# A change to a kernel

A Trainium2 kernel in raw Bass. Each change is traced through the code before it is run; then its result is given, and at the end why.

## The inputs

From the reference program:

~~~python
kernel_name = 'mk_seq_preln_d1_jaxref_r4_6e9f82'
~~~

The reference program's inputs, by name, type and shape:

~~~text
L0_attn_u: float32 [4, 2048, 256]
L0_attn_W_in: float32 [1024, 256]
L0_attn_b_in: float32 [1024]
L0_attn_W_x: float32 [48, 512]
L0_attn_b_x: float32 [48]
L0_attn_W_dt: float32 [512, 16]
L0_attn_b_dt: float32 [512]
L0_attn_A_log: float32 [512, 16]
L0_attn_D: float32 [512]
L0_attn_W_out: float32 [256, 512]
L0_attn_b_out: float32 [256]
L0_ffn_Wg: float32 [4, 256]
L0_ffn_bg: float32 [4]
L0_ffn_Wi: float32 [1024, 256]
L0_ffn_Wo: float32 [256, 1024]
L0_ffn_A: float32 [4, 4, 256]
L0_ffn_B: float32 [4, 1024, 4]
~~~

## The kernel

This version passes the check below. Parts that the changes do not touch are left out, as marked.

~~~python
from contextlib import ExitStack
import concourse.bass as bass
from concourse import mybir
F32 = mybir.dt.float32
F32R = mybir.dt.float32r
ALU = mybir.AluOpType
ACT = mybir.ActivationFunctionType
AX = mybir.AxisListType.X
P = 128
BATCH, SEQ, D = 4, 2048, 256
DI, NS, RANK = 512, 16, 16
FF, NE, LR = 1024, 4, 4
T = 512
NC = BATCH * SEQ // T
TT = T // P
KD = D // P
M = DI // P
J = P // 32
KG = NS // 4
STEPS = M * KG
UNITS = STEPS * J
NF = FF // P
NP = 2 * TT
EPS = 1e-5
BIG = 1e18
PE_SIDE = [
# ... lines 27 to 43 left out
ACT_SIDE = [
# ... lines 45 to 61 left out
DVE_SIDE = [
# ... lines 63 to 79 left out
POOL_SIDE = [
# ... lines 81 to 97 left out
SP_SIDE = [
# ... lines 99 to 115 left out
BANKS = 3
POOL_STEPS = [s for s in range(STEPS) if s % 3]
V_PAIRS = [(s, h) for s in range(STEPS) for h in range(2) if h == 0 or s not in POOL_STEPS]
BANK_JOBS = "ABCDEFGHIJTK"
LAST_H = 9
LOOP_FROM, LOOP_TO = 2, NC - 2
PHASE = {"pre": 0, "main": 1, "post": 2, "late": 3}
def split_table(table):
    rows = [[[x.strip() for x in part.split(",") if x.strip()] for part in row.split("|")] for row in table]
    return [row + [[]] * (J - len(row)) for row in rows]
SIDE = {"pe": split_table(PE_SIDE), "act": split_table(ACT_SIDE), "dve": split_table(DVE_SIDE),
        "pool": split_table(POOL_SIDE), "sp": split_table(SP_SIDE)}
def bank_jobs():
    return [x for row in SIDE["pe"] for part in row for x in part if x[0] in BANK_JOBS]
def place(engine, name):
    for s, row in enumerate(SIDE[engine]):
        for j, part in enumerate(row):
            for x in part:
                if x.startswith(name):
                    return J * s + j + UNITS * PHASE[x.split()[1]]
# ... lines 136 to 150 left out
def parts_of(c):
    got = set()
    if 0 <= c < NC:
        got.add("main")
    if c + 1 < NC:
        got.add("pre")
    if 0 <= c - 1 < NC:
        got.add("post")
    if 0 <= c - 2 < NC:
        got.add("late")
    return got
BANK = assign_banks()
AHEAD = {"pre": 1, "main": 0, "post": -1, "late": -2}
PE_PHASE = {x[:2]: x.split()[1] for x in bank_jobs()}
def used(name, c, ahead):
    def count(at):
        n = 0
        for body in range(-1, at + 1):
            for x in bank_jobs():
                if x.split()[1] in parts_of(body) and BANK[x[:2]] == BANK[name]:
                    n += 1
                if body == at and x[:2] == name:
                    break
        return n
    off = ahead - AHEAD[PE_PHASE[name]]
    if isinstance(c, int):
        return count(c + off)
    first, slope = count(LOOP_FROM + off), count(LOOP_FROM + 1 + off) - count(LOOP_FROM + off)
    assert all(count(x + off) == first + (x - LOOP_FROM) * slope for x in range(LOOP_FROM, LOOP_TO))
    return c * slope + (first - LOOP_FROM * slope)
def block_program(nc, u, w_in, b_in, w_x, b_x, w_dt, b_dt, a_log, d_skip, w_out, b_out, w_ga, b_g, w_i, w_o,
                  lora_b, ident_in, nsum_in, tri_in, out):
    with ExitStack() as ctx:
        def sb(name, shape, dt=F32):
            return ctx.enter_context(nc.sbuf_tensor(name, shape, dt))
        def sem(name):
            return ctx.enter_context(nc.semaphore(name))
        bc_dram = nc.dram_tensor("bc_scratch", (2, NS, T), F32, kind="Internal").ap()
        rep_dram = nc.dram_tensor("rep_scratch", (2, M, P, T), F32, kind="Internal").ap()
        w_in_sb = sb("w_in_sb", [P, KD, 2 * DI])
        w_x_sb = sb("w_x_sb", [P, M, P])
        w_dt_st = sb("w_dt_st", [P, DI], F32R)
        w_out_sb = sb("w_out_sb", [P, M, D])
        w_ga_sb = sb("w_ga_sb", [P, KD, NE + NE * LR])
        w_i_sb = sb("w_i_sb", [P, KD, FF])
        w_o_sb = sb("w_o_sb", [P, NF, D])
        lora_st = sb("lora_st", [P, FF], F32R)
        ident = sb("ident", [P, P])
        nsum = sb("nsum", [P, 32])
        tri = sb("tri", [P, TT, NE, NE])
        b_in_sb = sb("b_in_sb", [P, 2 * M])
# ... lines 202 to 213 left out
        dt_st = sb("dt_st", [P, T], F32R)
        z_dt = sb("z_dt", [P, 2, T])
        e_dt = sb("e_dt", [P, 2, T])
        z_gate = [sb(f"z_gate{i}", [P, T]) for i in range(2)]
        e_gate = sb("e_gate", [P, T])
        gated = [sb(f"gated{i}", [P, M, T]) for i in range(2)]
        b_rep = sb("b_rep", [P, KG, T])
        c_rep = sb("c_rep", [P, KG, T])
        dt_rep = [sb(f"dt_rep{i}", [P, J, T]) for i in range(2)]
        dx_rep = [sb(f"dx_rep{i}", [P, J, T]) for i in range(2)]
# ... lines 224 to 251 left out
        eq = sb("eq", [P, TT, NE, NE])
        sel = sb("sel", [P, 2, TT, NE])
        change = sb("change", [P, TT, NE])
        own2 = sb("own2", [P, TT, NE])
        wgt = [sb(f"wgt{i}", [P, 2, TT]) for i in range(2)]
        pk = sb("pk", [P, TT, 2, 2, 2, NE * LR])
        decay = ctx.enter_context(nc.psum_tensor("decay", [P, J, T], F32))
        y_ps = ctx.enter_context(nc.psum_tensor("y_ps", [P, T], F32))
        banks = [ctx.enter_context(nc.psum_tensor(f"bank{i}", [P, 512], F32)) for i in range(BANKS)]
        filled = [sem(f"filled{i}") for i in range(BANKS)]
        freed = [sem(f"freed{i}") for i in range(BANKS)]
        (w_first, w_later, zeroed, a_ready, raw_rounded, weights_split, xin_loaded, ln1_part, ln1_root, ln1_newton, xn_ready,
         dt_hi, exp_dt, log_dt, delta_ready, dx_ready, bc_stored, rep_stored, ln1_var, ln2_var, ln1_halved,
         ln2_halved) = (sem(n) for n in (
            "w_first", "w_later", "zeroed", "a_ready", "raw_rounded", "weights_split", "xin_loaded", "ln1_part", "ln1_root",
            "ln1_newton", "xn_ready", "dt_hi", "exp_dt", "log_dt", "delta_ready", "dx_ready",
            "bc_stored", "rep_stored", "ln1_var", "ln2_var", "ln1_halved", "ln2_halved"))
        rep_loaded = [sem(f"rep_loaded{i}") for i in range(2)]
        b_loaded = [sem(f"b_loaded{k}") for k in range(KG)]
        c_loaded = [sem(f"c_loaded{k}") for k in range(KG)]
        (decay_ready, input_ready, scan_done, state_kept, prod_vector, prod_pool, nsum_done, y_read, gated_ready,
         exp_z, clamp_z, log_z, sig_ready, silu_ready) = (sem(n) for n in (
            "decay_ready", "input_ready", "scan_done", "state_kept", "prod_vector", "prod_pool", "nsum_done", "y_read",
            "gated_ready", "exp_z", "clamp_z", "log_z", "sig_ready", "silu_ready"))
        (xr_loaded, ln2_part, ln2_root, ln2_newton, x2_ready, router, router_exp, r1_ready,
         z2_ready) = (sem(n) for n in (
            "xr_loaded", "ln2_part", "ln2_root", "ln2_newton", "x2_ready", "router", "router_exp",
            "r1_ready", "z2_ready"))
        sp_turn, dve_turn, last_sums = sem("sp_turn"), sem("dve_turn"), sem("last_sums")
        mask_step, second_step, weight_step = sem("mask_step"), sem("second_step"), sem("weight_step")
        weights_ready = sem("weights_ready")
        NEWTON_STEPS = 5
        def vector_products(c, s, h):
            return len(V_PAIRS) * c + V_PAIRS.index((s, h)) + 1
        def pool_products(c, s):
            return len(POOL_STEPS) * c + POOL_STEPS.index(s) + 1
        out_stored = [sem(f"out_stored{t}") for t in range(TT)]
        block = ctx.enter_context(nc.Block())
        def at_least(eng, s, value):
            if not (isinstance(value, int) and value <= 0):
                eng.wait_ge(s, value)
        def chunk_of(c, when):
            return c + AHEAD[when]
        def is_last(q):
            return isinstance(q, int) and q == NC - 1
        def odd_of(par, when):
            return (par + {"pre": 1, "main": 0, "post": 1, "late": 0}[when]) % 2
        def wait_filled(eng, name, c, when):
            eng.wait_ge(filled[BANK[name]], used(name, c, AHEAD[when]))
            return banks[BANK[name]], freed[BANK[name]]
        def wait_read(eng, c, when, letter, numbers, own=None):
            latest = {}
            for place_, job in enumerate(bank_jobs()):
                if job[0] == letter and int(job[1]) in numbers:
                    at = (-AHEAD[job.split()[1]], place_)
                    latest[BANK[job[:2]]] = max(latest.get(BANK[job[:2]], ((-9, 0), "")), (at, job[:2]))
            for b, (_, name) in latest.items():
                if b != own:
                    eng.wait_ge(freed[b], used(name, c, AHEAD[when]))
        def sweep(eng, body):
            for c in (-1, 0, 1):
                body(c, c % BATCH, parts_of(c))
            with eng.Fori(0, (NC - 4) // BATCH) as turn:
                for off in range(BATCH):
                    body(turn * BATCH + (2 + off), (2 + off) % BATCH, parts_of(2))
            for c in (NC - 2, NC - 1, NC, NC + 1):
                body(c, c % BATCH, parts_of(c))
        def side(engine, s, j, parts):
            for job in SIDE[engine][s][j]:
                if job.split()[1] in parts:
                    yield job[0], int(job[1]), job.split()[1], job
# ... lines 323 to 329 left out
        def wait_first(eng):
            eng.wait_ge(w_first, 16 * len(first_loads))
        def wait_later(eng):
            eng.wait_ge(w_later, 16 * len(later_loads))
        @block.sync
        def _(sp):
            sp.dma_start(xin[:], u[0].rearrange("(t p) d -> p t d", p=P)).then_inc(xin_loaded, 16)
            for dst, src in first_loads:
                sp.dma_start(dst, src).then_inc(w_first, 16)
            for dst, src in later_loads:
                sp.dma_start(dst, src).then_inc(w_later, 16)
            def load_rep(c, m):
                for kind, dst in enumerate((dt_rep, dx_rep)):
                    for n in range(4):
                        sp.dma_start(dst[m % 2][32 * n:32 * n + 32, :, :],
                                     rep_dram[kind, m].rearrange("(j d) t -> d j t", j=J)).then_inc(rep_loaded[m % 2], 16)
            def load_bc(which, k):
                dst, s = ((b_rep, b_loaded), (c_rep, c_loaded))[which]
                for n in range(4):
                    sp.dma_start(dst[32 * n:32 * n + 32, k, :],
                                 bc_dram[which, 4 * k + n:4 * k + n + 1, :].to_broadcast([32, T])).then_inc(s[k], 16)
            def waits(*needs):
                for s_, at in needs:
                    at_least(sp, s_, at)
                    if not isinstance(at, int):
                        sp.sem_inc(sp_turn, 1)
            def filled_by(name, c, ahead):
                return filled[BANK[name]], used(name, c, ahead)
            def read_by(name, c, ahead):
                return freed[BANK[name]], used(name, c, ahead)
            def store_rep(c, pair):
                back = [(rep_loaded[i], 256 * c - (128 if pair == 0 else 0)) for i in range(2)]
                waits(*back, (delta_ready, 2 * c + pair + 1), (dx_ready, 2 * c + pair + 1))
                for kind, src in enumerate((e_dt, z_dt)):
                    sp.dma_start(rep_dram[kind, 2 * pair:2 * pair + 2].rearrange("m p t -> p m t"),
                                 src[:]).then_inc(rep_stored, 16)
            def chunk_rows(dram, c):
                return dram[bass.ds(c, 1)]
            def store_out(t, when, job, c, par):
                dst = chunk_rows(out, chunk_of(c, when))
                waits(read_by(f"K{t}", c, AHEAD[when]))
                sp.dma_start(dst[:, t * P:(t + 1) * P, :].rearrange("o p d -> p (o d)"),
                             x1[odd_of(par, when)][:, t, :]).then_inc(out_stored[t], 16)
            def body(c, par, parts):
                def past(m):
                    return (decay_ready, UNITS * c + KG * J * m), (input_ready, STEPS * c + KG * m)
                def multiplied(at, s):
                    if s in POOL_STEPS:
                        return (prod_vector, vector_products(at, s, 0)), (prod_pool, pool_products(at, s))
                    return ((prod_vector, vector_products(at, s, 1)),)
                for s in range(STEPS):
                    m, k = divmod(s, KG)
                    if "main" in parts and s == 0:
                        if "post" in parts:
                            waits(*multiplied(c - 1, STEPS - 1))
                        load_bc(1, KG - 1)
                    if "main" in parts and k == 1 and m + 1 < M:
                        waits(*past(m), (rep_stored, 64 * c + 32 * (2 if m >= 1 else 1)))
                        load_rep(c, m + 1)
                    if "pre" in parts and s == 2 and (not isinstance(c, int) or c + 2 < NC):
                        src = chunk_rows(u, c + 2)
                        waits(filled_by("A1", c, 1))
                        sp.dma_start(xin[:], src.rearrange("o (t p) d -> p (o t) d", p=P)).then_inc(xin_loaded, 16)
                    if "main" in parts and s == 4:
                        store_rep(c, 1)
                    for _, t, when, job in side("sp", s, 0, parts):
                        store_out(t, when, job, c, par)
                    if "pre" in parts and s == 8:
                        back = [(x[kk], 64 * (c + 1)) for kk in range(KG) for x in (b_loaded, c_loaded)]
                        waits(read_by("C0", c, 1), *back)
                        sp.dma_start(bc_dram[0], dbc[16:32, :]).then_inc(bc_stored, 16)
                        sp.dma_start(bc_dram[1], dbc[48:64, :]).then_inc(bc_stored, 16)
                    if "main" in parts and s == 11:
                        src = chunk_rows(u, c)
                        if "post" in parts:
                            waits(filled_by("G1", c, -1))
                        sp.dma_start(xr[:], src.rearrange("o (t p) d -> p (o t) d", p=P)).then_inc(xr_loaded, 16)
                    if "pre" in parts and s == 13:
                        store_rep(c + 1, 0)
                        waits((rep_stored, 64 * (c + 1) + 32), *past(M - 1))
                        load_rep(c + 1, 0)
                    if "pre" in parts and s >= 12:
                        if s == 12:
                            waits((bc_stored, 32 * (c + 2)))
                        waits((input_ready, STEPS * c + s + 1))
                        load_bc(0, s - 12)
                        if s > 12:
                            if "main" in parts:
                                waits(*multiplied(c, s - 1))
                            load_bc(1, s - 13)
            sweep(sp, body)
            for t in range(TT):
                sp.wait_ge(out_stored[t], 16 * NC)
        @block.tensor
        def _(pe):
            wait_first(pe)
            def job_pe(letter, i, when, job, c, par):
                q, odd = chunk_of(c, when), odd_of(par, when)
                if letter == "S":
                    t, half = divmod(i, 2)
# ... lines 430 to 435 left out
                ps = banks[b]
                at_least(pe, freed[b], used(job[:2], c, AHEAD[when]) - 1)
                def needs(other, *numbers):
                    wait_read(pe, c, when, other, numbers, own=b)
                if letter in "AG":
                    pe.wait_ge(xn_ready if letter == "A" else x2_ready, TT * (q + 1))
                    src = xin if letter == "A" else xr
                    for t in range(TT):
# ... lines 444 to 512 left out
            def body(c, par, parts):
                if isinstance(c, int) and c == 0:
                    wait_later(pe)
                    pe.wait_ge(weights_split, 3)
                for s in range(STEPS):
                    for job in side("pe", s, 0, parts):
                        job_pe(*job, c, par)
                    if s >= 2 and "main" in parts:
                        sum_states(c, s - 2)
                    if s < 2 and "post" in parts:
                        sum_states(c - 1, STEPS - 2 + s)
                    for job in side("pe", s, 1, parts):
                        job_pe(*job, c, par)
            sweep(pe, body)
        @block.scalar
        def _(act):
# ... lines 529 to 535 left out
            def job_act(letter, i, when, job, c, par):
                q, odd = chunk_of(c, when), odd_of(par, when)
                big = not isinstance(q, int)
                if letter == "A":
                    ps, free = wait_filled(act, job[:2], c, when)
                    nc.scalar.copy(xn_t[odd][:, i, :], ps[:]).then_inc(free, 1)
                elif letter == "B":
                    at_least(act, y_read, M * (q - 2) + i + 1 if big or q >= 2 else 0)
                    at_least(act, dx_ready, 2 * (q - 1) if big or q >= 2 else 0)
                    ps, free = wait_filled(act, job[:2], c, when)
                    nc.scalar.activation(x_t[odd][:, i, :], ps[:], ACT.Identity, bias=b_in_sb[:, i:i + 1]).then_inc(free, 1)
                elif letter == "C":
                    at_least(act, bc_stored, 32 * q)
                    ps, _ = wait_filled(act, job[:2], c, when)
                    nc.scalar.activation(dbc[:], ps[:], ACT.Identity, bias=b_x_sb[:, 0:1])
                    nc.scalar.activation(dt_st[:], ps[:], ACT.Identity, bias=b_x_sb[:, 0:1]).then_inc(dt_hi, 1)
                elif letter == "D":
                    if i % 2 == 0:
                        at_least(act, rep_stored, 64 * q + 32 * (i // 2))
                    ps, free = wait_filled(act, job[:2], c, when)
                    nc.scalar.activation(z_dt[:, i % 2, :], ps[:], ACT.Relu, bias=b_dt_sb[:, i:i + 1])
                    nc.scalar.activation(e_dt[:, i % 2, :], ps[:], ACT.Abs, bias=b_dt_sb[:, i:i + 1]).then_inc(free, 1)
                elif letter == "L":
                    wait_read(act, c, when, "D", (2 * i, 2 * i + 1))
                    nc.scalar.activation(e_dt[:], e_dt[:], ACT.Exp, scale=-1.0).then_inc(exp_dt, 1)
                elif letter == "M":
                    act.wait_ge(exp_dt, 2 * q + i + 1)
                    nc.scalar.activation(e_dt[:], e_dt[:], ACT.Ln, bias=1.0).then_inc(log_dt, 1)
                elif letter == "E":
                    at_least(act, gated_ready, M * q + i - 1)
                    ps, _ = wait_filled(act, job[:2], c, when)
                    nc.scalar.activation(z_gate[i % 2][:], ps[:], ACT.Identity, bias=b_in_sb[:, M + i:M + i + 1])
                    nc.scalar.activation(ps[:], ps[:], ACT.Exp, scale=-1.0, bias=nb_z[:, i:i + 1]).then_inc(exp_z, 1)
                elif letter == "Z":
                    act.wait_ge(clamp_z, M * q + i + 1)
                    at_least(act, silu_ready, M * q + i)
                    b = BANK[f"E{i}"]
                    nc.scalar.activation(e_gate[:], banks[b][:], ACT.Ln).then_inc(freed[b], 1)
                    wait_read(act, c, when, "E", [i])
                    nc.scalar.activation(e_gate[:], e_gate[:], ACT.Exp, scale=-1.0).then_inc(sig_ready, 1)
                elif letter == "R":
                    ve, rs, var, root = (ve1, rs1, ln1_var, ln1_root) if i == 1 else (ve2, rs2, ln2_var, ln2_root)
                    act.wait_ge(var, q + 1)
                    nc.scalar.activation(rs[:], ve[:], ACT.Ln).then_inc(root, 1)
                    act.wait_ge(root, 2 * q + 1)
                    nc.scalar.activation(rs[:], rs[:], ACT.Exp, scale=-0.5).then_inc(root, 1)
                elif letter in "OQ":
                    src, dst, rs, nt, newton, done = ((xin, xin, rs1, nt1, ln1_newton, xn_ready) if letter == "O"
                                                      else (x1[odd], xr, rs2, nt2, ln2_newton, x2_ready))
                    act.wait_ge(newton, NEWTON_STEPS * (q + 1))
                    nc.scalar.activation(dst[:, i, :], src[:, i, :], ACT.Identity, scale=rs[:, i:i + 1],
# ... lines 587 to 597 left out
                elif letter == "J":
# ... lines 599 to 601 left out
                    if (i >= 2 or not isinstance(q, int) or q >= 1) and BANK[before] != BANK[job[:2]]:
                        act.wait_ge(filled[BANK[before]], used(before, c, AHEAD[when] - (i < 2)))
                    ps, _ = wait_filled(act, job[:2], c, when)
                    nc.scalar.activation(r1[i % 2][:], ps[:], ACT.Relu, scale=wgt[odd][:, 0, i // 2:i // 2 + 1]).then_inc(r1_ready, 1)
# ... lines 606 to 610 left out
                elif letter == "T":
                    product = f"K{(i // 2 - 1) % TT}"
                    if (i >= 2 or not isinstance(q, int) or q >= 1) and BANK[product] != BANK[job[:2]]:
                        act.wait_ge(filled[BANK[product]], used(product, c, AHEAD[when] - (i < 2)))
                    ps, free = wait_filled(act, job[:2], c, when)
                    nc.scalar.copy(r_t[:, 4 * (i % 2):4 * (i % 2) + 4, :].rearrange("p f t -> p (f t)"), ps[:]).then_inc(free, 1)
            def body(c, par, parts):
                for s in range(STEPS):
                    m, k = divmod(s, KG)
                    for j in range(J):
                        if j in (0, 2) and s >= 1 and "main" in parts:
                            keep_state(c, par % BATCH, s - 1, j // 2)
                        if j in (0, 2) and s == 0 and "post" in parts:
                            keep_state(c - 1, (par - 1) % BATCH, STEPS - 1, j // 2)
                        if "main" in parts:
                            if j == 0 and k == 0:
                                act.wait_ge(rep_loaded[m % 2], 256 * c + 128 * (m // 2 + 1))
                            if j in (0, 2):
                                at_least(act, state_kept, 2 * (STEPS * c + s) - 1 + j // 2)
                            nc.scalar.activation(decay[:, j, :], dt_rep[m % 2][:, j, :], ACT.Exp,
                                                 scale=a_sb[:, J * s + j:J * s + j + 1]).then_inc(decay_ready, 1)
                        for job in side("act", s, j, parts):
                            job_act(*job, c, par)
            def keep_state(c, b, s, h):
                js = slice(2 * h, 2 * h + 2)
                if h == 1 and s in POOL_STEPS:
                    act.wait_ge(scan_done, UNITS * c + J * (s + 1))
                    last = hs[s % 4][:, js, T - 1]
                else:
                    act.wait_ge(prod_vector, vector_products(c, s, h))
                    last = decay[:, js, T - 1]
                nc.scalar.copy(state[:, b, J * s + 2 * h:J * s + 2 * h + 2], last).then_inc(state_kept, 1)
            sweep(act, body)
        @block.vector
        def _(dve):
            v = nc.vector
            v.memset(state[:], 0.0)
            for n, value in enumerate((EPS, -0.5, 1.5, -1.0)):
                last = v.memset(consts[:, n], value)
            last.then_inc(zeroed, 1)
            def split_weights(st, raw, done):
                v.tensor_copy(st[:], raw).then_inc(raw_rounded, 1)
                dve.wait_ge(raw_rounded, done)
                for lo in (32, 96):
                    last = v.tensor_tensor(st[lo:lo + 32], raw[lo:lo + 32], st[lo:lo + 32].bitcast(F32), ALU.subtract)
                last.then_inc(weights_split, 1)
            def split_lora(st, raw, done):
                for choice in range(2):
                    half = slice(64 * choice, 64 * choice + 64)
                    last = v.tensor_copy(st[half], raw[half, choice])
                last.then_inc(raw_rounded, 1)
                dve.wait_ge(raw_rounded, done)
                for choice in range(2):
                    rest = slice(64 * choice + 32, 64 * choice + 64)
                    last = v.tensor_tensor(st[rest], raw[rest, choice], st[rest].bitcast(F32), ALU.subtract)
                last.then_inc(weights_split, 1)
            def stats(i, q, src, st, mv, part):
                if i == 0:
                    for t in range(TT):
                        last = v.bn_stats(st[:, t, :], src[:, t, :])
                else:
                    dve.wait_ge(part, 2 * q + 1)
                    dve.sem_inc(dve_turn, 1)
                    for t in range(TT):
                        last = v.bn_aggr(mv[:, t, :], st[:, t, :])
                last.then_inc(part, 1)
            def job_dve(letter, i, when, job, c, par):
                q, odd = chunk_of(c, when), odd_of(par, when)
                if letter == "N":
                    if i == 0:
                        dve.wait_ge(xin_loaded, 16 * (q + 1))
                    stats(i, q, xin, st1, mv1, ln1_part)
                elif letter == "P":
                    if i == 0:
                        wait_read(dve, c, when, "F", range(TT))
                    stats(i, q, x1[odd], st2, mv2, ln2_part)
                elif letter == "C":
                    dve.wait_ge(dt_hi, q + 1)
                    b = BANK[job[:2]]
                    v.scalar_tensor_tensor(out=dt_st[64:128], in0=banks[b][64:128], scalar=b_x_sb[64:128, 0:1],
                                           in1=dt_st[64:128].bitcast(F32), op0=ALU.add,
                                           op1=ALU.subtract).then_inc(freed[b], 1)
                elif letter == "W":
                    dve.wait_ge(exp_z, M * q + i + 1)
                    b = BANK[f"E{i}"]
                    v.tensor_scalar(banks[b][:], banks[b][:], BIG, 1.0, ALU.min, ALU.add).then_inc(clamp_z, 1)
                elif letter == "Y":
                    dve.wait_ge(nsum_done, STEPS * q + KG * (i + 1))
                    v.scalar_tensor_tensor(out=gated[odd][:, i, :], in0=x_t[odd][:, i, :], scalar=d_sb[:, i:i + 1],
                                           in1=y_ps[:], op0=ALU.mult, op1=ALU.add).then_inc(y_read, 1)
                elif letter == "F":
                    if i == 0:
                        dve.wait_ge(xr_loaded, 16 * (q + 1))
                    at_least(dve, out_stored[i], 16 * (q - 1))
                    ps, free = wait_filled(dve, job[:2], c, when)
                    v.tensor_tensor(x1[odd][:, i, :], ps[:, 0:D], xr[:, i, :], ALU.add).then_inc(free, 1)
                elif letter == "K":
                    ps, free = wait_filled(dve, job[:2], c, when)
                    v.tensor_tensor(x1[odd][:, i, :], ps[:, 0:D], x1[odd][:, i, :], ALU.add).then_inc(free, 1)
                elif letter == "H":
# ... lines 711 to 713 left out
            def route(i, c, when, q):
# ... lines 715 to 724 left out
                if i == 0:
                    dve.wait_ge(filled[b], used("H0", c, AHEAD[when]))
                    v.tensor_tensor(lg[:], z[:, :, 0:NE], b_g_sb[:], ALU.add)
                    last = v.tensor_tensor(lgp, z[:, :, 0:NE], b_g_sb[:], ALU.add)
                else:
                    dve.wait_ge(mask_step, LAST_H * q + i)
                if i == 1:
                    v.tensor_reduce(mx[:], lg[:], AX, ALU.max)
# ... lines 733 to 746 left out
                elif i == 6:
                    v.tensor_tensor(own2[:], lgp, sel[:, 1], ALU.mult)
                    v.scalar_tensor_tensor(out=change[:], in0=rank, scalar=1.0, in1=sel[:, 0], op0=ALU.is_equal,
                                           op1=ALU.subtract)
                    last = v.tensor_tensor(msk[:, :, 0], low, sel[:, 0].unsqueeze(3).to_broadcast([P, TT, NE, LR]), ALU.mult)
                elif i == 7:
                    v.tensor_reduce(second, own2[:], AX, ALU.add)
                    last = v.tensor_tensor(msk[:, :, 1], low, change[:].unsqueeze(3).to_broadcast([P, TT, NE, LR]), ALU.mult)
                elif i >= 8:
                    flat = ps[:, 256:384].rearrange("p (t w) -> p t w", w=NE * LR)
                    both = [P, 2 * TT, 2, NE * LR]
                    parts_ = pk[:].rearrange("p t a b c w -> p (t a) b c w")
                    if i == 8:
                        v.tensor_tensor(lm[:, :, NE], second, mx[:], ALU.subtract).then_inc(router, 1)
                        last = v.tensor_copy(parts_[:, :, :, 0].bitcast(F32R), flat.unsqueeze(2).to_broadcast(both))
                    else:
                        last = v.tensor_tensor(parts_[:, :, :, 1], flat.unsqueeze(2).to_broadcast(both), parts_[:, :, :, 0],
                                               ALU.subtract)
                last.then_inc(freed[b] if i == LAST_H else mask_step, 1)
            def weigh_choices(i, q, odd):
                if i == 0:
                    dve.wait_ge(router_exp, q + 1)
                    v.tensor_reduce(sm[:], pexp[:, :, 0:NE], AX, ALU.add).then_inc(weight_step, 1)
                else:
                    dve.wait_ge(weight_step, q + 1)
                    v.reciprocal(wgt[odd][:, 0], sm[:]).then_inc(second_step, 1)
            def times_c(c, s, h):
                if (s, h) not in V_PAIRS:
                    return
                k, js = s % KG, slice(2 * h, 2 * h + 2)
                dve.wait_ge(scan_done, UNITS * c + J * s + 2 * h + 2)
                if s < KG and h == 0:
                    dve.wait_ge(c_loaded[k], 64 * (c + 1))
                v.tensor_tensor(hs[s % 4][:, js, :], decay[:, js, :], c_rep[:, k, :].unsqueeze(1).to_broadcast([P, 2, T]),
                                ALU.mult).then_inc(prod_vector, 1)
            def scan(c, b, s, j):
                if j == 0:
                    dve.wait_ge(input_ready, STEPS * c + s + 1)
                dve.wait_ge(decay_ready, UNITS * c + J * s + j + 1)
                kept = j >= 2 and s in POOL_STEPS
                n = J * s + j
                v.tensor_tensor_scan(hs[s % 4][:, j, :] if kept else decay[:, j, :], decay[:, j, :], hs[s % 4][:, j, :],
                                     state[:, b, n:n + 1], ALU.mult, ALU.add).then_inc(scan_done, 1)
            def body(c, par, parts):
                for s in range(STEPS):
                    if "main" not in parts and "pre" in parts and s == 2:
                        wait_first(dve)
                        split_weights(w_dt_st, hs[1][:, 0, :], 1)
                    for j in range(J):
                        if "main" in parts:
                            scan(c, par % BATCH, s, j)
                            if j == 0 and s >= 1:
                                times_c(c, s - 1, 1)
                            elif j == 2:
                                times_c(c, s, 0)
                        if j == 0 and s == 0 and "post" in parts:
                            times_c(c - 1, STEPS - 1, 1)
                        for job in side("dve", s, j, parts):
                            job_dve(*job, c, par)
                if "main" not in parts and "pre" in parts:
                    wait_later(dve)
                    v.tensor_scalar(ones[:], ident[:], 0.0, 1.0, ALU.mult, ALU.add)
                    split_weights(b_out_st, raw_b_out, 2)
                    split_lora(lora_st, raw_lora, 3)
            sweep(dve, body)
        @block.gpsimd
        def _(pool):
            wait_later(pool)
            def job_pool(letter, i, when, job, c, par):
                q, odd = chunk_of(c, when), odd_of(par, when)
                g = nc.gpsimd
                if letter == "U":
                    pool.wait_ge(delta_ready, 2 * q + i + 1)
                    g.tensor_tensor(z_dt[:], e_dt[:], x_t[odd][:, 2 * i:2 * i + 2, :], ALU.mult).then_inc(dx_ready, 1)
                elif letter == "S":
                    pool.wait_ge(sig_ready, M * q + i + 1)
                    g.tensor_tensor(z_gate[i % 2][:], z_gate[i % 2][:], e_gate[:], ALU.mult).then_inc(silu_ready, 1)
                elif letter == "G":
                    pool.wait_ge(y_read, M * q + i + 1)
                    pool.wait_ge(silu_ready, M * q + i + 1)
                    g.tensor_tensor(gated[odd][:, i, :], gated[odd][:, i, :], z_gate[i % 2][:], ALU.mult).then_inc(gated_ready, 1)
                elif letter == "R" and is_last(q):
                    wait_read(pool, c, when, "J", [i])
                    g.tensor_tensor(r1[i % 2][:], r1[i % 2][:], r2[i % 2][:], ALU.add).then_inc(last_sums, 1)
                elif letter == "A":
                    var, mv, ve, nw, part, halved = ((ln1_var, mv1, ve1, nw1, ln1_part, ln1_halved) if i == 1
                                                     else (ln2_var, mv2, ve2, nw2, ln2_part, ln2_halved))
                    pool.wait_ge(part, 2 * (q + 1))
                    g.tensor_tensor(ve[:], mv[:, :, 1], consts[:, 0], ALU.add).then_inc(var, 1)
                    g.tensor_tensor(nw[:, 4], mv[:, :, 0], consts[:, 3], ALU.mult)
                    pool.wait_ge(var, q + 1)
                    g.tensor_tensor(nw[:, 3], ve[:], consts[:, 1], ALU.mult).then_inc(halved, 1)
                elif letter == "O":
                    rs, nt, nw, root, newton, halved = ((rs1, nt1, nw1, ln1_root, ln1_newton, ln1_halved) if i == 1
                                                        else (rs2, nt2, nw2, ln2_root, ln2_newton, ln2_halved))
                    pool.wait_ge(root, 2 * (q + 1))
                    g.tensor_tensor(nw[:, 0], rs[:], rs[:], ALU.mult).then_inc(newton, 1)
                    pool.wait_ge(newton, NEWTON_STEPS * q + 1)
                    pool.wait_ge(halved, q + 1)
                    g.tensor_tensor(nw[:, 1], nw[:, 0], nw[:, 3], ALU.mult).then_inc(newton, 1)
                    pool.wait_ge(newton, NEWTON_STEPS * q + 2)
                    g.tensor_tensor(nw[:, 2], nw[:, 1], consts[:, 2], ALU.add).then_inc(newton, 1)
                    pool.wait_ge(newton, NEWTON_STEPS * q + 3)
                    g.tensor_tensor(rs[:], rs[:], nw[:, 2], ALU.mult).then_inc(newton, 1)
                    pool.wait_ge(newton, NEWTON_STEPS * q + 4)
                    g.tensor_tensor(nt[:], nw[:, 4], rs[:], ALU.mult).then_inc(newton, 1)
                elif letter == "W":
                    pool.wait_ge(second_step, q + 1)
                    g.tensor_tensor(wgt[odd][:, 1], pexp[:, :, NE], wgt[odd][:, 0], ALU.mult).then_inc(weights_ready, 1)
                elif letter == "V":
                    pool.wait_ge(log_dt, 2 * q + i + 1)
                    g.tensor_tensor(e_dt[:], e_dt[:], z_dt[:], ALU.add).then_inc(delta_ready, 1)
            def times_b(c, par, s):
                m, k = divmod(s, KG)
                if k == 0:
                    pool.wait_ge(rep_loaded[m % 2], 256 * c + 128 * (m // 2 + 1))
                if m == 0:
                    pool.wait_ge(b_loaded[k], 64 * (c + 1))
                at_least(pool, nsum_done, STEPS * c + s - 3)
                nc.gpsimd.tensor_tensor(hs[s % 4][:], dx_rep[m % 2][:], b_rep[:, k, :].unsqueeze(1).to_broadcast([P, J, T]),
                                        ALU.mult).then_inc(input_ready, 1)
            def times_c(c, s):
                if s not in POOL_STEPS:
                    return
                k = s % KG
                pool.wait_ge(scan_done, UNITS * c + J * (s + 1))
                pool.wait_ge(state_kept, 2 * (STEPS * c + s + 1))
                if s < KG:
                    pool.wait_ge(c_loaded[k], 64 * (c + 1))
                nc.gpsimd.tensor_tensor(hs[s % 4][:, 2:4, :], hs[s % 4][:, 2:4, :],
                                        c_rep[:, k, :].unsqueeze(1).to_broadcast([P, 2, T]), ALU.mult).then_inc(prod_pool, 1)
            def body(c, par, parts):
                for s in range(STEPS):
                    if "main" in parts:
                        if s + 1 < STEPS:
                            times_b(c, par, s + 1)
                        elif "pre" in parts:
                            times_b(c + 1, par, 0)
                        if s >= 1:
                            times_c(c, s - 1)
                    if s == 0 and "post" in parts:
                        times_c(c - 1, STEPS - 1)
                    for job in side("pool", s, 0, parts):
                        job_pool(*job, c, par)
                if "main" not in parts and "pre" in parts:
                    times_b(0, par, 0)
            sweep(pool, body)
def kernel(**inputs):
    import numpy as _np
# ... lines 896 to 900 left out
    def blocks(a):
        return a.reshape(-1, P, a.shape[-1]).transpose(1, 0, 2)
# ... lines 903 to 920 left out
    arrays = dict(
# ... lines 922 to 925 left out
        lora_b=lora, ident_in=_np.eye(P, dtype=f32), nsum_in=_np.tile(_np.eye(32, dtype=f32), (4, 1)), tri_in=tri)
    nc = _bacc.Bacc("TRN2", target_bir_lowering=False, num_devices=1, dynamic_dma_scratch_size=2048)
    ins, args = {}, {}
    for name, a in arrays.items():
        ins[f"in_{name}"] = _np.ascontiguousarray(a)
        args[name] = nc.dram_tensor(f"in_{name}", a.shape, _mybir.dt.from_np(a.dtype), kind="ExternalInput").ap()
    out = nc.dram_tensor("out_x", (NC, T, D), _mybir.dt.from_np(_np.dtype(f32)), kind="ExternalOutput").ap()
# ... lines 933 to 937 left out
~~~

## The check

Each version is built for the chip and then run in the instruction-level simulator with its race detector on. The run must end, and the outputs must be finite and agree with the reference within bounds. A version can fail by a data race, a semaphore race, a deadlock, NaN or inf, wrong values, a read of memory that it has not written, or a refusal by the build. The simulator fills memory that was never written with NaN and refuses most reads of bytes that still belong to an earlier tile. The race detector takes semaphore waits and drains, with what follows from them, as order. Queue order serves between TensorE's matmuls and transposes, except in the row-tile case below; on another engine it does not order a compute instruction's write after an earlier compute instruction's read, whatever the distance. It also counts as data races, when nothing orders them, two engines on one PSUM bank and 32-partition quadrant, reads included; two matmuls from different row tiles of one tiling mode into one bank and quadrant; and two Pool instructions in which different Q7 cores both read or both write the same 16 partitions, the cores being counted from each operand's start partition. A wait on an engine's compute instruction covers its earlier compute instructions. Most reads of SBUF or PSUM bytes last written under another tensor's name are refused, padding included.

## Change 1, to the kernel above

~~~diff
--- before.py
+++ after.py
@@ -186,7 +186,7 @@
         def sem(name):
             return ctx.enter_context(nc.semaphore(name))
         bc_dram = nc.dram_tensor("bc_scratch", (2, NS, T), F32, kind="Internal").ap()
-        rep_dram = nc.dram_tensor("rep_scratch", (2, M, P, T), F32, kind="Internal").ap()
+        rep_dram = nc.dram_tensor("rep_scratch", (2, M, 32, J, T), F32, kind="Internal").ap()
         w_in_sb = sb("w_in_sb", [P, KD, 2 * DI])
         w_x_sb = sb("w_x_sb", [P, M, P])
         w_dt_st = sb("w_dt_st", [P, DI], F32R)
@@ -266,7 +266,8 @@
             "w_first", "w_later", "zeroed", "a_ready", "raw_rounded", "weights_split", "xin_loaded", "ln1_part", "ln1_root",
             "ln1_newton", "xn_ready", "dt_hi", "exp_dt", "log_dt", "delta_ready", "dx_ready",
             "bc_stored", "rep_stored", "ln1_var", "ln2_var", "ln1_halved", "ln2_halved"))
-        rep_loaded = [sem(f"rep_loaded{i}") for i in range(2)]
+        dt_loaded = [sem(f"dt_loaded{i}") for i in range(2)]
+        dx_loaded = [sem(f"dx_loaded{i}") for i in range(2)]
         b_loaded = [sem(f"b_loaded{k}") for k in range(KG)]
         c_loaded = [sem(f"c_loaded{k}") for k in range(KG)]
         (decay_ready, input_ready, scan_done, state_kept, prod_vector, prod_pool, nsum_done, y_read, gated_ready,
@@ -339,15 +340,14 @@
             for dst, src in later_loads:
                 sp.dma_start(dst, src).then_inc(w_later, 16)
             def load_rep(c, m):
-                for kind, dst in enumerate((dt_rep, dx_rep)):
-                    for n in range(4):
-                        sp.dma_start(dst[m % 2][32 * n:32 * n + 32, :, :],
-                                     rep_dram[kind, m].rearrange("(j d) t -> d j t", j=J)).then_inc(rep_loaded[m % 2], 16)
+                for kind, dst, loaded in ((1, dx_rep, dx_loaded), (0, dt_rep, dt_loaded)):
+                    sp.dma_start(dst[m % 2][:],
+                                 rep_dram[kind, m].rearrange("d j t -> d (j t)").unsqueeze(0).to_broadcast(
+                                     [4, 32, J * T])).then_inc(loaded[m % 2], 16)
             def load_bc(which, k):
                 dst, s = ((b_rep, b_loaded), (c_rep, c_loaded))[which]
-                for n in range(4):
-                    sp.dma_start(dst[32 * n:32 * n + 32, k, :],
-                                 bc_dram[which, 4 * k + n:4 * k + n + 1, :].to_broadcast([32, T])).then_inc(s[k], 16)
+                sp.dma_start(dst[:, k, :],
+                             bc_dram[which, 4 * k:4 * k + 4, :].unsqueeze(1).to_broadcast([4, 32, T])).then_inc(s[k], 16)
             def waits(*needs):
                 for s_, at in needs:
                     at_least(sp, s_, at)
@@ -358,11 +358,12 @@
             def read_by(name, c, ahead):
                 return freed[BANK[name]], used(name, c, ahead)
             def store_rep(c, pair):
-                back = [(rep_loaded[i], 256 * c - (128 if pair == 0 else 0)) for i in range(2)]
+                back = [(loaded[i], 32 * c - (16 if pair == 0 else 0)) for loaded in (dt_loaded, dx_loaded) for i in range(2)]
                 waits(*back, (delta_ready, 2 * c + pair + 1), (dx_ready, 2 * c + pair + 1))
                 for kind, src in enumerate((e_dt, z_dt)):
-                    sp.dma_start(rep_dram[kind, 2 * pair:2 * pair + 2].rearrange("m p t -> p m t"),
-                                 src[:]).then_inc(rep_stored, 16)
+                    for i in range(2):
+                        sp.dma_start(rep_dram[kind, 2 * pair + i].rearrange("d j t -> j d t"),
+                                     src[:, i, :]).then_inc(rep_stored, 16)
             def chunk_rows(dram, c):
                 return dram[bass.ds(c, 1)]
             def store_out(t, when, job, c, par):
@@ -624,7 +625,7 @@
                             keep_state(c - 1, (par - 1) % BATCH, STEPS - 1, j // 2)
                         if "main" in parts:
                             if j == 0 and k == 0:
-                                act.wait_ge(rep_loaded[m % 2], 256 * c + 128 * (m // 2 + 1))
+                                act.wait_ge(dt_loaded[m % 2], 32 * c + 16 * (m // 2 + 1))
                             if j in (0, 2):
                                 at_least(act, state_kept, 2 * (STEPS * c + s) - 1 + j // 2)
                             nc.scalar.activation(decay[:, j, :], dt_rep[m % 2][:, j, :], ACT.Exp,
@@ -859,7 +860,7 @@
             def times_b(c, par, s):
                 m, k = divmod(s, KG)
                 if k == 0:
-                    pool.wait_ge(rep_loaded[m % 2], 256 * c + 128 * (m // 2 + 1))
+                    pool.wait_ge(dx_loaded[m % 2], 32 * c + 16 * (m // 2 + 1))
                 if m == 0:
                     pool.wait_ge(b_loaded[k], 64 * (c + 1))
                 at_least(pool, nsum_done, STEPS * c + s - 3)
~~~

### Trace

1. Hunks in order.
 - `rep_dram` becomes (2, M, 32, J, T); element count is unchanged, since 32·4 = 128.
 - `rep_loaded[2]` is replaced by `dt_loaded[2]` and `dx_loaded[2]`.
 - `load_rep` issues one broadcast DMA per kind (was four), dx first, each adding 16 to its own semaphore.
 - `load_bc` issues one broadcast DMA (was four), adding 16 to `s[k]`.
 - `store_rep` has new `back` waits, and two DMAs per kind (four in all, was two) on `rep_stored`.
 - ACT waits `dt_loaded[m % 2]`; Pool `times_b` waits `dx_loaded[m % 2]`.

2. DRAM layout. Old row index was j·32+d, read as "(j d) t -> d j t". The store now writes view "d j t -> j d t" of shape [4, 32, 512] from `src[:, i, :]`, [128, 512]. Partition p = 32j+d therefore lands at [d, j, :]. The load takes [32, 2048] repeated four times into [128, 4, 512], so partition 32n+d gets row d. The mapping is the old one. The source repeats and the destination does not, which the Trainium skill allows. The SBUF side keeps partitions in dim 0. Both sides hold equal element counts (65536 for a store, 262144 for a load). Whether the builder accepts unequal dim lists is not shown.

3. Engine spread. The load's outermost source dim is 4, so the Trainium skill gives k of at most 4. HWDGE still brings the semaphore to 16, since the sequencer writes the remainder. Descriptors stay far below 65,535 per engine. This is a speed matter only.

4. `dt_loaded` and `dx_loaded` counts. Slot 0 takes m = 0, 2 and slot 1 takes m = 1, 3, so each gets 32 per chunk. ACT asks `32 * c + 16 * (m // 2 + 1)`: at c = 0, m = 0 that is 16; at m = 2, 32; at c = 5, m = 3, 192. These match. `back` for pair 0 of chunk c asks 32c − 16: m = 0 and 1 of pair 0 in chunk c−1 are loaded. For pair 1 it asks 32c, the end of chunk c−1. At c = 0 the values are −16 and 0 and are skipped. These close.

5. Does ACT reading only `dt_rep`, and Pool only `dx_rep`, leave anything uncovered? ACT's exponentials read `dt_rep`, and `times_b` reads `dx_rep`. Each waits the semaphore of its own buffer. Reuse is covered by `past(m)`, with decay_ready and input_ready. Closed.

6. `rep_stored` counts. Increments are now 4·16 = 64 per `store_rep`, hence 128 per chunk. The waits were left alone: `(rep_stored, 64 * (c + 1) + 32)` in body, `64 * c + 32 * (2 if m >= 1 else 1)`, and ACT's `64 * q + 32 * (i // 2)`.
 First trip, body c = −1, s = 13: `store_rep(0, 0)` issues kind 0 i 0, kind 0 i 1, kind 1 i 0, kind 1 i 1, all on `rep_stored`. The next wait is 64·0+32 = 32. Any half of the 64 increments can meet it.
 The Trainium skill says DMA completion is not FIFO per issuing engine, and that DMAs in flight sharing one semaphore can fill each other's count. The wait therefore identifies no particular DMA.

7. What follows that wait? `past(M - 1)` at c = −1 is nonpositive: decay_ready 64·(−1)+48 = −16 and input_ready −16+12 = −4, both skipped. `load_rep(0, 0)` then reads `rep_dram[1, 0]`, written by the third store, with nothing ordering that store before the read. The same 32 lets ACT's D2 (i = 2, q = 0) overwrite `z_dt` and `e_dt` while stores still read them. So the wait is ambiguous and a data race stands directly behind it.

8. `b_loaded` and `c_loaded` counts. `load_bc` adds 16 per chunk to `b_loaded[k]`, yet Pool still has `pool.wait_ge(b_loaded[k], 64 * (c + 1))`. At c = 0, k = 0 it needs 64. In body −1 at s = 12 SP issues `load_bc(0, 0)`, giving 16. The next addition for chunk 1 lies in body 0 at s = 12, behind `(input_ready, STEPS * c + s + 1)` = 13. `input_ready` comes from Pool's `times_b`, which is stuck at its first call. That is a cycle: Pool never passes 64. DVE's `c_loaded` wait and SP's `back` have the same defect.

9. Order of the two faults. SP reaches the `rep_stored` wait at s = 13 of body −1. Its inputs there are delta_ready 1 and dx_ready 1, which Pool's V and U jobs supply. Does Pool reach them before its stuck call? `times_b(0, par, 0)` stands after the whole step loop of body −1, so pre jobs come first. The exact table rows are left out, but U and V of pair 0 must precede SP's s = 13 store for chunk 0 in the passing version. SP thus meets the half-count wait before the stall of step 8 stops the run.

10. Weighing. The hang is certain if the run gets that far. The `rep_stored` wait of 32 against four unordered DMAs worth 64 comes earlier, and the race detector is on. The wait precedes the racing `load_rep` read, so the ambiguous wait is met first, the data race second, the deadlock third. The forecast is a semaphore race on `rep_stored`, with the data race or the hang as the nearest alternatives.

Verdict before the run: it fails with a semaphore race (chance of passing: 2 in 100).

### Result

The version failed with a semaphore race.

~~~text
SemaphoreRace: SP (I-86) waits for semaphore $123 rep_stored >= 32, which can be met by SP (I-81) (incremented it to 16), SP (I-82) (incremented it to 32) and also by SP (I-83) (incremented it to 48), SP (I-84) (incremented it to 64): on hardware the wait may pass after either.
~~~

## Trying a fix

Step 6 found this fault. I-81 to I-84 are the four stores of `store_rep(0, 0)`, raising `rep_stored` to 64; I-86 is SP's wait for 32. Every `rep_stored` wait must double, and step 8's stale `b_loaded` and `c_loaded` counts must fall from 64 to 16 per chunk.

~~~diff
--- before.py
+++ after.py
@@ -386,5 +386,5 @@
                         load_bc(1, KG - 1)
                     if "main" in parts and k == 1 and m + 1 < M:
-                        waits(*past(m), (rep_stored, 64 * c + 32 * (2 if m >= 1 else 1)))
+                        waits(*past(m), (rep_stored, 128 * c + 64 * (2 if m >= 1 else 1)))
                         load_rep(c, m + 1)
                     if "pre" in parts and s == 2 and (not isinstance(c, int) or c + 2 < NC):
@@ -397,5 +397,5 @@
                         store_out(t, when, job, c, par)
                     if "pre" in parts and s == 8:
-                        back = [(x[kk], 64 * (c + 1)) for kk in range(KG) for x in (b_loaded, c_loaded)]
+                        back = [(x[kk], 16 * (c + 1)) for kk in range(KG) for x in (b_loaded, c_loaded)]
                         waits(read_by("C0", c, 1), *back)
                         sp.dma_start(bc_dram[0], dbc[16:32, :]).then_inc(bc_stored, 16)
@@ -408,5 +408,5 @@
                     if "pre" in parts and s == 13:
                         store_rep(c + 1, 0)
-                        waits((rep_stored, 64 * (c + 1) + 32), *past(M - 1))
+                        waits((rep_stored, 128 * (c + 1) + 64), *past(M - 1))
                         load_rep(c + 1, 0)
                     if "pre" in parts and s >= 12:
@@ -553,5 +553,5 @@
                 elif letter == "D":
                     if i % 2 == 0:
-                        at_least(act, rep_stored, 64 * q + 32 * (i // 2))
+                        at_least(act, rep_stored, 128 * q + 64 * (i // 2))
                     ps, free = wait_filled(act, job[:2], c, when)
                     nc.scalar.activation(z_dt[:, i % 2, :], ps[:], ACT.Relu, bias=b_dt_sb[:, i:i + 1])
@@ -778,5 +778,5 @@
                 dve.wait_ge(scan_done, UNITS * c + J * s + 2 * h + 2)
                 if s < KG and h == 0:
-                    dve.wait_ge(c_loaded[k], 64 * (c + 1))
+                    dve.wait_ge(c_loaded[k], 16 * (c + 1))
                 v.tensor_tensor(hs[s % 4][:, js, :], decay[:, js, :], c_rep[:, k, :].unsqueeze(1).to_broadcast([P, 2, T]),
                                 ALU.mult).then_inc(prod_vector, 1)
@@ -863,5 +863,5 @@
                     pool.wait_ge(dx_loaded[m % 2], 32 * c + 16 * (m // 2 + 1))
                 if m == 0:
-                    pool.wait_ge(b_loaded[k], 64 * (c + 1))
+                    pool.wait_ge(b_loaded[k], 16 * (c + 1))
                 at_least(pool, nsum_done, STEPS * c + s - 3)
                 nc.gpsimd.tensor_tensor(hs[s % 4][:], dx_rep[m % 2][:], b_rep[:, k, :].unsqueeze(1).to_broadcast([P, J, T]),
@@ -874,5 +874,5 @@
                 pool.wait_ge(state_kept, 2 * (STEPS * c + s + 1))
                 if s < KG:
-                    pool.wait_ge(c_loaded[k], 64 * (c + 1))
+                    pool.wait_ge(c_loaded[k], 16 * (c + 1))
                 nc.gpsimd.tensor_tensor(hs[s % 4][:, 2:4, :], hs[s % 4][:, 2:4, :],
                                         c_rep[:, k, :].unsqueeze(1).to_broadcast([P, 2, T]), ALU.mult).then_inc(prod_pool, 1)
~~~

Each `rep_stored` wait now counts whole groups of four stores, and the next group starts only after `delta_ready` work behind ACT's wait. The B and C waits match one DMA per chunk. The `back` waits in `store_rep` hold, because `past(m)` orders each later load behind the use of the earlier one. The remaining risks are a count in a left-out line and the element order of the unequal DMA shapes, which the first run did not reach far enough to check. Chance of passing: 88 in 100.

The patched version passed the check.

The run confirms that, with both sets of counts mended, the program ends with right values; it was not run on a chip. The patch cures the fault: each `rep_stored` wait takes whole groups of four stores. The change is kept whole. `load_rep(0, 0)` also waits for the stores of m = 1, which it does not read; the kernel before the change did so too, since each of its two stores carried both m. No run tested the B and C hunks alone.

## Why change 1 failed

A wait for at least a count names particular DMAs only if it needs every increment issued so far, or if those it does not count are ordered after it or after the ones it counts. The message applies that rule. Before the change a pair had two DMAs, worth exactly the 32 asked, so both had to finish.

The fault is real on a chip as well: the Trainium skill (DMA: Bandwidth & Descriptors) says that completion is not FIFO per issuing engine.

The trace in hindsight. The forecast was right, and step 6 decided it. Steps 4 and 7 hold when recounted: the ACT wait at c = 5, m = 3 is 160 + 32 = 192, and both needs of `past(M - 1)` at c = −1 are negative and skipped.

The result settles step 9, whose job positions rested on left-out table rows: SP does reach the wait. It also settles step 2's doubt about unequal dim lists, since the program was built and ran; the patched version's right values bear out the row mapping. Step 8's hang, 16 against 64, follows from the code but was never run, because the patched version mends those waits together with the `rep_stored` ones.

To carry over. When a change alters how many DMAs feed one semaphore, recompute every wait on it: each threshold must need all increments issued so far, unless the rest are ordered after the wait or after the increments that it counts. Where neither holds, give each group of DMAs its own semaphore.
